# A change to a kernel

A Trainium2 kernel in Tile. Each change is traced through the code before it is run; then its result is given, and at the end why.

## The inputs

From the reference program:

~~~python
kernel_name = 'mk_prb_d2_jaxref_r8_0c3c84'
~~~

The reference program's inputs, by name, type and shape:

~~~text
L0_attn_x: float32 [8, 512, 128]
L0_attn_Q: float32 [64, 128, 16]
L0_attn_K: float32 [64, 128, 16]
L0_attn_V: float32 [64, 128, 16]
L0_attn_W: float32 [128, 64, 16]
L0_ffn_router_weight: float32 [32, 128]
L0_ffn_e_score_bias: float32 [32]
L0_ffn_gate_up_proj: float32 [32, 128, 128]
L0_ffn_down_proj: float32 [32, 128, 64]
L0_ffn_shared_gate_w: float32 [128, 128]
L0_ffn_shared_up_w: float32 [128, 128]
L0_ffn_shared_down_w: float32 [128, 128]
L1_attn_norm_w: float32 [128]
L1_attn_Wq: float32 [128, 128]
L1_attn_Wk: float32 [128, 64]
L1_attn_Wv: float32 [128, 64]
L1_attn_Wo: float32 [128, 128]
L1_attn_gate: float32 []
L1_attn_log_temperature: float32 []
L1_ffn_qweights: int32 [6, 128, 128]
L1_ffn_scales: float32 [6, 128, 8]
L1_ffn_biases: float32 [6, 128]
L1_ffn_lora_a: float32 [6, 32, 128]
L1_ffn_lora_b: float32 [6, 128, 32]
L1_ffn_ln_gamma: float32 [3, 128]
L1_ffn_ln_beta: float32 [3, 128]
~~~

## The kernel

This version passes the check below. Parts that the changes do not touch are left out, as marked.

~~~python
import math
from contextlib import ExitStack, contextmanager
import concourse.bass as bass
import concourse.tile as tile
from concourse import mybir
from concourse._compat import with_exitstack
from concourse.masks import make_causal_mask, make_identity
F32 = mybir.dt.float32
I32 = mybir.dt.int32
AF = mybir.ActivationFunctionType
ALU = mybir.AluOpType
AX = mybir.AxisListType
P = 128
B, L, D = 8, 512, 128
NT = L // P
TT = B * NT
LN_EPS = 1e-5
H0, DK0 = 16, 64
NPAIR = H0 // 2
# ... lines 20 to 22 left out
H1, KV1, DK1 = 4, 2, 32
RMS_EPS = 1e-6
L2_EPS2 = 1e-24
NBLK, GROUP, RANK = 3, 16, 32
MASKED = -1.0e30
HUGE = 3.0e38
@with_exitstack
def kernel_body(ctx: ExitStack, tc: tile.TileContext, a: dict, out: bass.AP):
    nc = tc.nc
    const = ctx.enter_context(tc.tile_pool(name="const", bufs=1))
    work = ctx.enter_context(tc.tile_pool(name="work", bufs=2))
    small = ctx.enter_context(tc.tile_pool(name="small", bufs=6))
    banks = {}
    @contextmanager
    def psum(**bufs):
        assert sum(bufs.values()) <= 8
        with tc.tile_pool(name="ps", bufs=1, space=bass.MemoryType.PSUM) as pool:
            outer, banks["pool"], banks["bufs"] = dict(banks), pool, bufs
            yield
            banks.clear()
            banks.update(outer)
    def bank(tag, name):
        return banks["pool"].tile([P, 512], F32, tag=tag, name=name, bufs=banks["bufs"][tag])
    def bank_a(name):
        return bank("a", name)
    def bank_b(name):
        return bank("b", name)
    def bank_c(name):
        return bank("c", name)
    x_b, x_in = [], a["x"].rearrange("b (t p) d -> b p t d", p=P)
    for b in range(B):
        t = const.tile([P, NT, D], F32, name=f"x_{b}", tag=f"x_{b}")
        nc.sync.dma_start(out=t, in_=x_in[b])
        x_b.append(t)
    def load(name, shape, src, dtype=F32, pool=const, eng=None):
# ... lines 58 to 64 stand in the diff
    wv = load("wv", [P, H0 * DK0], a["V"], pool=w0)
    wz = load("wz", [P, NPAIR, D], a["W"].rearrange("(c p) d -> p c d", p=P), pool=w0)
    wr = load("wr", [P, E], a["router"], pool=w0)
    ebias = load("ebias", [P, E], a["ebias"].partition_broadcast(P), pool=w0)
    wsgu = load("wsgu", [P, 2, P], a["shared_gu"], pool=w0)
    wsd = load("wsd", [P, D], a["shared_down"], pool=w0)
    norm_w = load("norm_w", [P, 1], a["norm_w"])
    wqkv_in = load("wqkv", [P, 256], a["wqkv"])
    wo = load("wo", [P, D], a["wo"])
    gate = load("gate", [P, 1], a["gate"].partition_broadcast(P))
    logt = load("logt", [P, 1], a["logt"].partition_broadcast(P))
    qw = load("qw", [P, 2 * NBLK, D], a["qweights"].rearrange("n o d -> o n d"), I32)
    qs = load("qs", [P, 2 * NBLK, D // GROUP], a["scales"].rearrange("n o g -> o n g"))
    la = load("la", [RANK, 2 * NBLK, D], a["lora_a"].rearrange("n r d -> r n d"))
    lbt = load("lbt", [RANK, 2 * NBLK, D], a["lora_b"].rearrange("n r o -> r n o"))
    bias_row = load("bias_row", [1, 2 * NBLK, D], a["biases"].unsqueeze(0))
    bias_col = load("bias_col", [P, 2 * NBLK], a["biases_t"])
    gamma = load("gamma", [P, NBLK], a["gamma"])
    beta = load("beta", [P, NBLK], a["beta"])
    ident = const.tile([P, P], F32, name="ident")
    make_identity(nc, ident)
    mask = const.tile([P, L], F32, name="mask")
    nc.gpsimd.memset(mask, 0.0)
# ... lines 88 to 95 stand in the diff
        if lower is None:
            nc.vector.tensor_scalar(t, src, scale, eps, ALU.mult, ALU.add)
        else:
            nc.vector.tensor_scalar(t, src, scale, lower, ALU.mult, ALU.max)
        nc.gpsimd.tensor_tensor(dst, t, neg_half[:, :n], ALU.pow)
    def ln_stats(rows):
        n = len(rows)
        mv = small.tile([P, n, 2], F32, name="mv", tag="mv")
        for t, r in enumerate(rows):
            st = small.tile([P, 6], F32, name="bn", tag="bn")
            nc.vector.bn_stats(st, r)
            nc.vector.bn_aggr(mv[:, t, :], st)
        rstd = small.tile([P, n], F32, name="rstd", tag="rstd")
        inv_sqrt(rstd, mv[:, :, 1], 1.0, LN_EPS)
        return mv, rstd
    def normalised(dst, src, mv, rstd, t):
        nc.vector.tensor_scalar(
            dst, src, mv[:, t, 0:1], rstd[:, t : t + 1], ALU.subtract, ALU.mult
        )
    def transposed(dst, src, copy):
        ps = bank_b("tp")
# ... lines 117 to 161 stand in the diff
    for b in range(B):
        mv, rstd = ln_stats([x_b[b][:, t, :] for t in range(NT)])
        xn = work.tile([P, NT, D], F32, name="xn", tag="xn", bufs=2)
        for t in range(NT):
            normalised(xn[:, t, :], x_b[b][:, t, :], mv, rstd, t)
        xt = w0.tile([P, L], F32, name=f"xnT_{b}", tag=f"xnT_{b}")
        transposed(xt, xn, nc.scalar.copy)
        xnT.append(xt)
    comb = w0.tile([P, TT, E], F32, name="comb")
    with tc.tile_pool(name="route", bufs=1) as rp:
        ex = rp.tile([P, TT, E], F32, name="ex")
        half = TT // 2
        for g in range(2):
            lg = bank_b("lg").rearrange("p (t e) -> p t e", e=E)
            for t in range(half):
                b, tb = divmod(g * half + t, NT)
                nc.tensor.matmul(
                    lg[:, t, :], lhsT=xnT[b][:, tb * P : (tb + 1) * P], rhs=wr,
                    start=True, stop=True,
                )
            mx = rp.tile([P, half], F32, name="mx", tag="mx", bufs=2)
            nc.vector.tensor_reduce(mx, lg, AX.X, ALU.max)
            nc.vector.tensor_tensor(
                ex[:, g * half : (g + 1) * half, :], lg,
                mx[:, :, None].to_broadcast([P, half, E]), ALU.subtract,
            )
        nc.scalar.activation(ex, ex, AF.Exp)
        rs = rp.tile([P, TT], F32, name="rs")
        nc.vector.tensor_reduce(rs, ex, AX.X, ALU.add)
        nc.vector.reciprocal(rs, rs)
        rw = rp.tile([P, TT, E], F32, name="rw")
        nc.vector.tensor_tensor(rw, ex, rs[:, :, None].to_broadcast([P, TT, E]), ALU.mult)
        cor = rp.tile([P, TT, E + 2], F32, name="cor")
        nc.gpsimd.memset(cor, NEG_PAD)
        nc.vector.tensor_tensor(
            cor[:, :, :E], rw, ebias[:, None, :].to_broadcast([P, TT, E]), ALU.add
# ... lines 198 to 206 left out
        nc.vector.tensor_tensor(rw, rw, ex, ALU.mult)
        ts = rp.tile([P, TT], F32, name="ts")
        nc.vector.tensor_reduce(ts, rw, AX.X, ALU.add)
        nc.vector.tensor_scalar_max(ts, ts, 1e-12)
        nc.vector.reciprocal(ts, ts)
        nc.vector.tensor_tensor(comb, rw, ts[:, :, None].to_broadcast([P, TT, E]), ALU.mult)
    stage.close()
    STEPS = ((3,), (2, 0), (1,))
    N0 = B * NPAIR
    load_of = {"dve": 0.0, "act": 0.0}
    def evacuate(dst, src, n, scale=None):
        dve, act = 0.16 + n * 1.04e-3, 0.2 + n * 0.75e-3
        if load_of["dve"] + dve <= load_of["act"] + act:
            load_of["dve"] += dve
            if scale is None:
                nc.vector.tensor_copy(dst, src)
            else:
                nc.vector.tensor_scalar_mul(dst, src, scale)
        else:
            load_of["act"] += act
            if scale is None:
                nc.scalar.copy(dst, src)
            else:
                nc.scalar.mul(dst, src, scale)
    sums = tc.tile_pool(name="sums", bufs=1, space=bass.MemoryType.DRAM)
    with (
        tc.tile_pool(name="att0", bufs=2) as ap,
        sums as dram,
        psum(s=3, t=2, y=1, m=2),
        tc.manual_schedule(),
    ):
        qk, vals, probs, pts, ssums, yts, scores = {}, {}, {}, {}, {}, {}, {}
        def project_qk(n, which):
            b, c = divmod(n, NPAIR)
            ps = bank("m", "qk_ps")
            w = (wq, wk)[which]
            nc.tensor.matmul(
                ps, lhsT=w[:, c * P : (c + 1) * P], rhs=xnT[b], start=True, stop=True
            )
            t = ap.tile([P, L], F32, name="qkT", tag=f"qkT{which}")
            evacuate(t, ps, L, None if which else 1.0 / D)
            qk[n, which] = t
        def project_v(b, g, t):
            if t == 0:
                vals[b, g] = ap.tile([P, NT, 512], F32, name="vs", tag="vs")
            ps = bank("m", "v_ps")
            nc.tensor.matmul(
                ps, lhsT=xnT[b][:, t * P : (t + 1) * P], rhs=wv[:, g * 512 : (g + 1) * 512],
                start=True, stop=True,
            )
            evacuate(vals[b, g][:, t, :], ps, 512)
        def spans(step):
            off = 0
            for i in STEPS[step]:
                yield i, off, (i + 1) * P
                off += (i + 1) * P
        def scores_of(n, step):
            qT, kT = qk[n, 0], qk[n, 1]
            sc = [bank("s", "sc") for _ in range(2)]
            for i, off, w in spans(step):
                for j in range(2):
                    r = slice(j * DK0, (j + 1) * DK0)
                    nc.tensor.matmul(
                        sc[j][:, off : off + w], lhsT=qT[r, i * P : (i + 1) * P],
                        rhs=kT[r, :w], start=True, stop=True,
                    )
            neg = ap.tile([P, 2, L], F32, name="neg", tag="neg")
            nmax = small.tile([P, 4], F32, name="nmax", tag="nmax")
            for k, (i, off, w) in enumerate(spans(step)):
                for j in range(2):
                    nc.vector.tensor_tensor_reduce(
                        out=neg[:, j, off : off + w], in0=sc[j][:, off : off + w],
                        in1=mask[:, L - w :], scale=-1.0, scalar=HUGE, op0=ALU.add,
                        op1=ALU.min, accum_out=nmax[:, 2 * k + j : 2 * k + j + 1],
                    )
                    load_of["dve"] += 0.24 + w * 1.06e-3
            scores[n, step] = neg, nmax
        def exponentials(n, step):
            b, c = divmod(n, NPAIR)
            if (c, step) == (0, 0):
                ssums[b] = ap.tile([P, 2, NPAIR, NT], F32, name="ssum", tag="ssum")
            neg, nmax = scores.pop((n, step))
            pr = ap.tile([P, 2, L], F32, name="pr", tag="pr")
            for k, (i, off, w) in enumerate(spans(step)):
                for j in range(2):
                    nc.scalar.activation(
                        pr[:, j, off : off + w], neg[:, j, off : off + w], AF.Exp,
                        bias=nmax[:, 2 * k + j : 2 * k + j + 1], scale=-1.0,
                        accum_out=ssums[b][:, j, c, i : i + 1],
                    )
                    load_of["act"] += 0.46 + w * 0.86e-3
            probs[n, step] = pr
        def transposes(n, step):
            if step == 0:
                pts[n] = ap.tile([P, 2, 4 * NT, P], F32, name="pT", tag="pT")
            pr, pt = probs.pop((n, step)), pts[n]
            blocks = 2 if step == 2 else 4
            first = STEPS[step][0]
            tp = [bank("t", "pt_ps") for _ in range(1 if step == 2 else 2)]
            for j in range(2):
                ps, at = (tp[0], j * 2) if step == 2 else (tp[j], 0)
                for k in range(blocks):
                    nc.tensor.transpose(
                        ps[:, (at + k) * P : (at + k + 1) * P], pr[:, j, k * P : (k + 1) * P],
                        ident,
                    )
                if step != 2:
                    evacuate(
                        pt[:, j, first :: NT, :], ps.rearrange("p (k q) -> p k q", q=P), 512
                    )
            if step == 2:
                evacuate(
                    pt[:, :, first : first + 2 * NT : NT, :],
                    tp[0].rearrange("p (j k q) -> p j k q", j=2, q=P), 512,
                )
        def values(n):
            b, c = divmod(n, NPAIR)
            pt, vs = pts.pop(n), vals[b, c // 4]
            y = bank("y", "yps")
            for k, lo, hi, i in ((0, 1, 4, 1), (0, 14, 15, 0), (1, 5, 8, 1), (2, 10, 12, 2), (3, 15, 16, 3)):
                for j in range(2):
                    h = (2 * c + j) % 8
                    nc.tensor.matmul(
                        y[j * DK0 : (j + 1) * DK0, i * P : (i + hi - lo) * P],
                        lhsT=vs[:, k, h * DK0 : (h + 1) * DK0],
                        rhs=pt[:, j, lo:hi, :].rearrange("p s q -> p (s q)"),
                        start=(lo == 1), stop=(k == NT - 1),
                    )
            yts[n] = ap.tile([P, L], F32, name="yT", tag="yT", bufs=12)
            evacuate(yts[n], y, L)
        def divisors(b):
            rinv = ap.tile([P, 2 * NPAIR * NT], F32, name="rinv", tag="rinv")
            nc.vector.reciprocal(rinv, ssums.pop(b).rearrange("p j c i -> p (j c i)"))
            ps = bank("m", "rT_ps")
            nc.tensor.transpose(ps[: 2 * NPAIR * NT, :P], rinv, ident)
            rT = ap.tile([2 * NPAIR * NT, P], F32, name="rT", tag="rT")
            nc.vector.tensor_copy(rT, ps[: 2 * NPAIR * NT, :P])
            rows = dram.tile([2, NPAIR * NT * P], F32, name=f"rows_{b}", tag=f"rows_{b}")
            nc.sync.dma_start(out=rows.rearrange("j (r q) -> (j r) q", q=P), in_=rT)
            rb = ap.tile([P, NPAIR, L], F32, name="rb", tag="rb", bufs=1)
# ... lines 347 to 351 left out
            for c in range(NPAIR):
                yt = yts[b * NPAIR + c]
                nc.gpsimd.tensor_tensor(yt, yt, rb[:, c, :], ALU.mult)
        def output(b):
            z = bank("m", "z").rearrange("p (t d) -> p t d", d=D)
            for t in range(NT):
                for c in range(NPAIR):
                    nc.tensor.matmul(
                        z[:, t, :], lhsT=yts[b * NPAIR + c][:, t * P : (t + 1) * P],
                        rhs=wz[:, c, :], start=(c == 0), stop=(c == NPAIR - 1),
                    )
            for c in range(NPAIR):
                del yts[b * NPAIR + c]
            nc.vector.scalar_tensor_tensor(x_b[b], z, 1.0 / H0, x_b[b], ALU.mult, ALU.add)
            load_of["dve"] += 0.75
        def other(tick):
            n, k = divmod(tick, 3)
            b, c = divmod(n, NPAIR)
# ... lines 370 to 374 left out
            elif b + 1 < B:
                project_v(b + 1, 0, c - 4)
            if b > 0 and (c, k) == (3, 0):
                output(b - 1)
# ... lines 379 to 382 left out
        scores_of(0, 0)
        for tick in range(3 * N0 + 3):
            if tick + 1 < 3 * N0:
                scores_of(*divmod(tick + 1, 3))
            if tick < 3 * N0:
                exponentials(*divmod(tick, 3))
            if 0 < tick <= 3 * N0:
                transposes(*divmod(tick - 1, 3))
            if tick < 3 * N0:
                other(tick)
            if tick >= 4 and (tick - 4) % 3 == 0:
                n = (tick - 4) // 3
                values(n)
# ... lines 396 to 407 stand in the diff
                acc = bank_c("acc")[:, :D]
                for g in range(4):
                    gs = slice(g * 512, (g + 1) * 512)
                    g_ps = bank_a("g_ps")
                    nc.tensor.matmul(g_ps, lhsT=tok, rhs=wgu[:, 0, gs], start=True, stop=True)
                    u_ps = bank_a("u_ps")
                    nc.tensor.matmul(u_ps, lhsT=tok, rhs=wgu[:, 1, gs], start=True, stop=True)
                    hm = mp.tile([P, 8, I_E], F32, name="hm", tag="hm")
                    hf = hm.rearrange("p e i -> p (e i)")
                    nc.scalar.activation(hf, g_ps, AF.Silu)
                    ce = comb[:, b * NT + t, g * 8 : (g + 1) * 8]
                    nc.gpsimd.tensor_tensor(
                        hm, hm, ce[:, :, None].to_broadcast([P, 8, I_E]), ALU.mult
                    )
                    nc.vector.tensor_tensor(hf, hf, u_ps, ALU.mult)
                    hT = mp.tile([P, 512], F32, name="hT", tag="hT")
                    transposed(
                        hT, hf.rearrange("p (c f) -> p c f", f=P),
                        nc.vector.tensor_copy if g % 2 else nc.scalar.copy,
                    )
                    for c in range(4):
                        nc.tensor.matmul(
                            acc, lhsT=hT[:, c * P : (c + 1) * P], rhs=wdn[:, 4 * g + c, :],
                            start=(g == 0 and c == 0), stop=False,
                        )
                s_ps = bank_a("s_ps")
                nc.tensor.matmul(
                    s_ps[:, :256], lhsT=tok, rhs=wsgu.rearrange("p k f -> p (k f)"),
                    start=True, stop=True,
                )
                sh = mp.tile([P, P], F32, name="sh", tag="sh")
                nc.scalar.activation(sh, s_ps[:, :P], AF.Silu)
                nc.vector.tensor_tensor(sh, sh, s_ps[:, P:256], ALU.mult)
                sT_ps = bank_b("sT_ps")
                nc.tensor.transpose(sT_ps[:, :P], sh, ident)
                sT = mp.tile([P, P], F32, name="sT", tag="sT")
# ... lines 444 to 591 stand in the diff
    from concourse.bass_utils import run_bass_kernel_spmd
    i = {k: np.asarray(v) for k, v in inputs.items()}
    gu = i["L0_ffn_gate_up_proj"].reshape(E, 2, I_E, D)
    laid = {
        "x": i["L0_attn_x"],
        "Q": i["L0_attn_Q"].transpose(1, 2, 0).reshape(D, -1),
        "K": i["L0_attn_K"].transpose(1, 2, 0).reshape(D, -1),
        "V": i["L0_attn_V"].transpose(1, 2, 0).reshape(D, -1),
        "W": i["L0_attn_W"].transpose(2, 1, 0).reshape(-1, D),
        "router": i["L0_ffn_router_weight"].T,
        "ebias": i["L0_ffn_e_score_bias"],
# ... lines 603 to 606 left out
        "norm_w": i["L1_attn_norm_w"].reshape(D, 1),
        "wqkv": np.concatenate([i["L1_attn_Wq"], i["L1_attn_Wk"], i["L1_attn_Wv"]], 1),
        "wo": i["L1_attn_Wo"],
        "gate": i["L1_attn_gate"].reshape(1),
        "logt": i["L1_attn_log_temperature"].reshape(1),
# ... lines 612 to 617 left out
        "gamma": i["L1_ffn_ln_gamma"].T,
        "beta": i["L1_ffn_ln_beta"].T,
# ... lines 620 to 622 left out
    for name, v in laid.items():
        v = np.ascontiguousarray(v)
        arrays[f"in_{name}"] = v
        args[name] = nc.dram_tensor(
            f"in_{name}", v.shape, mybir.dt.from_np(v.dtype), kind="ExternalInput"
        ).ap()
    out = nc.dram_tensor("out_0", (B, L, D), F32, kind="ExternalOutput").ap()
# ... lines 630 to 633 left out
~~~

## The check

Each version is built for the chip and then run in the instruction-level simulator with its race detector on. The run must end, and the outputs must be finite and agree with the reference within bounds. A version can fail by a data race, a semaphore race, a deadlock, NaN or inf, wrong values, a read of memory that it has not written, or a refusal by the build. The simulator fills memory that was never written with NaN and refuses most reads of bytes that still belong to an earlier tile. Tile gives a tile its slot at its first write; tiles of one tag take their slots in the order in which the code first writes them, while other ready work may be reordered; a deadlock over slots is found when the kernel is built.

## Change 1, to the kernel above

~~~diff
--- before.py
+++ after.py
@@ -58,7 +58,7 @@
         t = pool.tile(shape, dtype, name=f"{name}_sb", tag=f"{name}_sb", bufs=1)
         (eng or nc.scalar).dma_start(out=t, in_=src)
         return t
-    layer0 = ExitStack()
+    layer0, layer1 = ExitStack(), ExitStack()
     w0 = layer0.enter_context(tc.tile_pool(name="w0", bufs=1))
     wq = load("wq", [P, H0 * DK0], a["Q"], pool=w0)
     wk = load("wk", [P, H0 * DK0], a["K"], pool=w0)
@@ -88,8 +88,6 @@
     make_causal_mask(nc, mask[:, L - P :], MASKED)
     neg_half = const.tile([P, 32], F32, name="neg_half")
     nc.gpsimd.memset(neg_half, -0.5)
-    ones_row = const.tile([1, P], F32, name="ones_row")
-    nc.gpsimd.memset(ones_row, 1.0)
     def inv_sqrt(dst, src, scale, eps, lower=None):
         n = src.free_size()
         t = small.tile([P, n], F32, name="isq", tag="isq")
@@ -117,45 +115,6 @@
         for t in range(NT):
             nc.tensor.transpose(ps[:, t * P : (t + 1) * P], src[:, t, :], ident)
         copy(dst, ps)
-    def attention(heads, y, work):
-        nh, dv = len(heads), y.shape[2] // len(heads)
-        yps = bank_c("yps").rearrange("p (i j v) -> p i j v", i=NT, j=nh)
-        ssum = small.tile([P, NT, nh], F32, name="ssum", tag="ssum")
-        for i in range(NT):
-            n = (i + 1) * P
-            for j, (qT, kT, v) in enumerate(heads):
-                sc = bank_a("sc")
-                nc.tensor.matmul(
-                    sc[:, :n], lhsT=qT[:, i * P : n], rhs=kT[:, :n], start=True, stop=True
-                )
-                neg = work.tile([P, L], F32, name="neg", tag="neg")
-                nmax = small.tile([P, 1], F32, name="nmax", tag="nmax")
-                nc.vector.tensor_tensor_reduce(
-                    out=neg[:, :n], in0=sc[:, :n], in1=mask[:, L - n :], scale=-1.0,
-                    scalar=HUGE, op0=ALU.add, op1=ALU.min, accum_out=nmax,
-                )
-                pr = work.tile([P, L], F32, name="pr", tag="pr")
-                nc.scalar.activation(
-                    pr[:, :n], neg[:, :n], AF.Exp, bias=nmax, scale=-1.0,
-                    accum_out=ssum[:, i, j : j + 1],
-                )
-                pt_ps = bank_b("pt_ps")
-                for k in range(i + 1):
-                    ks = slice(k * P, (k + 1) * P)
-                    nc.tensor.transpose(pt_ps[:, ks], pr[:, ks], ident)
-                pt = work.tile([P, L], F32, name="pt", tag="pt")
-                nc.vector.tensor_copy(pt[:, :n], pt_ps[:, :n])
-                for k in range(i + 1):
-                    nc.tensor.matmul(
-                        yps[:, i, j, :], lhsT=pt[:, k * P : (k + 1) * P], rhs=v(k),
-                        start=(k == 0), stop=(k == i),
-                    )
-        rinv = small.tile([P, NT, nh], F32, name="rinv", tag="rinv")
-        nc.vector.reciprocal(rinv, ssum)
-        nc.vector.tensor_tensor(
-            y.rearrange("p i (j v) -> p i j v", j=nh), yps,
-            rinv[:, :, :, None].to_broadcast([P, NT, nh, dv]), ALU.mult,
-        )
     stage = ExitStack()
     stage.enter_context(psum(b=4))
     xnT = []
@@ -396,12 +355,129 @@
                 if n % NPAIR == NPAIR - 1:
                     divisors(n // NPAIR)
         output(B - 1)
-    with tc.tile_pool(name="moe", bufs=3) as mp, psum(a=4, b=2, c=2):
+    xnT1 = [None] * B
+    w1 = ctx.enter_context(tc.tile_pool(name="w1", bufs=1, side="right"))
+    pp = layer1.enter_context(tc.tile_pool(name="prep1", bufs=1, side="right"))
+    heads1, vals1, scores, probs, pts, ssums, yts = {}, {}, {}, {}, {}, {}, {}
+    nqk = H1 + KV1
+    def transposed1(src, name, pool, bufs=1):
+        ps = bank("m", "tp")
+        for t in range(NT):
+            nc.tensor.transpose(ps[:, t * P : (t + 1) * P], src[:, t, :], ident)
+        dst = pool.tile([P, L], F32, name=name, tag=name, bufs=bufs)
+        evacuate(dst, ps, L)
+        return dst
+    def prepared(b):
+        mv = small.tile([P, NT, 2], F32, name="mv1", tag="mv1")
+        for t in range(NT):
+            st = small.tile([P, 6], F32, name="bn", tag="bn")
+            nc.vector.bn_stats(st, x_b[b][:, t, :])
+            nc.vector.bn_aggr(mv[:, t, :], st)
+        load_of["dve"] += 1.8
+        rstd = small.tile([P, NT], F32, name="rstd1", tag="rstd1")
+        inv_sqrt(rstd, mv[:, :, 1], 1.0, LN_EPS)
+        yield
+        xn = pp.tile([P, NT, D], F32, name="xn1", tag="xn1", bufs=2)
+        nc.gpsimd.tensor_tensor(
+            xn, x_b[b], mv[:, :, 0:1].to_broadcast([P, NT, D]), ALU.subtract
+        )
+        nc.gpsimd.tensor_tensor(
+            xn, xn, rstd[:, :, None].to_broadcast([P, NT, D]), ALU.mult
+        )
+        ms = small.tile([P, NT], F32, name="ms", tag="ms")
+        nc.vector.tensor_tensor(ms, mv[:, :, 1], rstd, ALU.mult)
+        nc.vector.tensor_tensor(ms, ms, rstd, ALU.mult)
+        rms = small.tile([P, NT], F32, name="rms", tag="rms")
+        inv_sqrt(rms, ms, 1.0, RMS_EPS)
+        yield
+        xt = xnT1[b] = transposed1(xn, f"xnT1_{b}", w1)
+        nc.gpsimd.tensor_tensor(x_b[b], x_b[b], xn, ALU.add)
+        yield
+        qkv = pp.tile([P, NT, 256], F32, name="qkv", tag="qkv", bufs=3)
+        for t in range(0, NT, 2):
+            ps = bank("m", "qkv_ps").rearrange("p (t f) -> p t f", t=2)
+            for u in range(2):
+                nc.tensor.matmul(
+                    ps[:, u, :], lhsT=xt[:, (t + u) * P : (t + u + 1) * P], rhs=wqkv,
+                    start=True, stop=True,
+                )
+            nc.vector.tensor_tensor(
+                qkv[:, t : t + 2, :], ps,
+                rms[:, t : t + 2, None].to_broadcast([P, 2, 256]), ALU.mult,
+            )
+            load_of["dve"] += 0.69
+        vals1[b] = qkv
+        yield
+        sq = pp.tile([P, NT, nqk * DK1], F32, name="sqk", tag="sqk")
+        nc.gpsimd.tensor_tensor(
+            sq, qkv[:, :, : nqk * DK1], qkv[:, :, : nqk * DK1], ALU.mult
+        )
+        yield
+        s2 = small.tile([P, NT, nqk], F32, name="s2", tag="s2")
+        nc.vector.tensor_reduce(
+            s2, sq.rearrange("p t (h d) -> p t h d", d=DK1), AX.X, ALU.add
+        )
+        load_of["dve"] += 1.0
+        rn = small.tile([P, NT, nqk], F32, name="rn", tag="rn")
+        inv_sqrt(
+            rn.rearrange("p t h -> p (t h)"), s2.rearrange("p t h -> p (t h)"),
+            1.0, None, lower=L2_EPS2,
+        )
+        yield
+        qk = qkv[:, :, : nqk * DK1].rearrange("p t (h d) -> p t h d", d=DK1)
+        nc.vector.tensor_scalar_mul(rn[:, :, :H1], rn[:, :, :H1], tscale)
+        qn = pp.tile([P, NT, H1, DK1], F32, name="qn", tag="qn")
+        nc.gpsimd.tensor_tensor(
+            qn, qk[:, :, :H1], rn[:, :, :H1, None].to_broadcast([P, NT, H1, DK1]), ALU.mult
+        )
+        kn = pp.tile([P, NT, H1, DK1], F32, name="kn", tag="kn")
+        kr = kn.rearrange("p t (g r) d -> p t g r d", g=KV1)
+        for r in range(H1 // KV1):
+            nc.gpsimd.tensor_tensor(
+                kr[:, :, :, r, :], qk[:, :, H1:],
+                rn[:, :, H1:, None].to_broadcast([P, NT, KV1, DK1]), ALU.mult,
+            )
+        yield
+        heads1[b] = [
+            transposed1(t.rearrange("p t h d -> p t (h d)"), name, pp, 2)
+            for t, name in ((qn, "qT1"), (kn, "kT1"))
+        ]
+    PARTS = 8
+    with tc.tile_pool(name="moe", bufs=3) as mp, psum(a=4, b=2, c=1, m=1):
         wgu = load("wgu", [P, 2, E * I_E], a["gate_up"], pool=mp, eng=nc.sync)
         wdn = load(
             "wdn", [P, E // 2, D], a["down"].rearrange("(c p) d -> p c d", p=P), pool=mp,
             eng=nc.sync,
         )
+        wqkv = w1.tile([P, 256], F32, name="wqkv")
+        nc.vector.tensor_scalar_mul(wqkv, wqkv_in, norm_w)
+        tscale = w1.tile([P, 1], F32, name="tscale")
+        nc.scalar.activation(tscale, logt, AF.Exp)
+        row4 = w1.tile([P, NBLK, NT, D], F32, name="row4")
+        first_row = w1.tile([P, P], F32, name="first_row")
+        nc.gpsimd.memset(row4, 0.0)
+        nc.gpsimd.memset(first_row, 0.0)
+        nc.gpsimd.memset(first_row[:1], 1.0)
+        for n in range(NBLK):
+            nc.vector.tensor_copy(
+                row4[:1, n], bias_row[:, 2 * n, None, :].to_broadcast([1, NT, D])
+            )
+        wT = []
+        for n in range(2 * NBLK):
+            w = work.tile([P, D // GROUP, GROUP], F32, name="deq", tag="deq", bufs=2)
+            wf = w.rearrange("p g d -> p (g d)")
+            nc.vector.tensor_scalar(wf, qw[:, n, :], 1.0 / 7.5, -1.0, ALU.mult, ALU.add)
+            nc.vector.tensor_tensor(
+                w, w, qs[:, n, :, None].to_broadcast([P, D // GROUP, GROUP]), ALU.mult
+            )
+            lr = bank_b("lr")
+            nc.tensor.matmul(lr[:, :D], lhsT=lbt[:, n, :], rhs=la[:, n, :], start=True, stop=True)
+            nc.vector.tensor_tensor(wf, wf, lr[:, :D], ALU.add)
+            tp = bank_b("wt_ps")
+            nc.tensor.transpose(tp[:, :D], wf, ident)
+            wt = w1.tile([P, D], F32, name=f"wT_{n}", tag=f"wT_{n}")
+            nc.vector.tensor_copy(wt, tp[:, :D])
+            wT.append(wt)
         for b in range(B):
             for t in range(NT):
                 tok = xnT[b][:, t * P : (t + 1) * P]
@@ -444,148 +520,212 @@
                 nc.scalar.copy(sT, sT_ps[:, :P])
                 nc.tensor.matmul(acc, lhsT=sT, rhs=wsd, start=False, stop=True)
                 nc.vector.tensor_tensor(x_b[b][:, t, :], x_b[b][:, t, :], acc, ALU.add)
+            if b in (4, 6):
+                for _ in prepared(b // 2 - 2):
+                    pass
     layer0.close()
-    ctx.enter_context(psum(a=4, b=2, c=2))
-    w1 = ctx.enter_context(tc.tile_pool(name="w1", bufs=1))
-    wqkv = w1.tile([P, 256], F32, name="wqkv")
-    nc.vector.tensor_scalar_mul(wqkv, wqkv_in, norm_w)
-    tscale = w1.tile([P, 1], F32, name="tscale")
-    nc.scalar.activation(tscale, logt, AF.Exp)
-    row4 = w1.tile([1, NBLK, NT, D], F32, name="row4")
-    for n in range(NBLK):
-        nc.vector.tensor_copy(
-            row4[:, n], bias_row[:, 2 * n, None, :].to_broadcast([1, NT, D])
-        )
-    wT = []
-    for n in range(2 * NBLK):
-        w = work.tile([P, D // GROUP, GROUP], F32, name="deq", tag="deq", bufs=2)
-        wf = w.rearrange("p g d -> p (g d)")
-        nc.vector.tensor_scalar(wf, qw[:, n, :], 1.0 / 7.5, -1.0, ALU.mult, ALU.add)
-        nc.vector.tensor_tensor(
-            w, w, qs[:, n, :, None].to_broadcast([P, D // GROUP, GROUP]), ALU.mult
-        )
-        lr = bank_b("lr")
-        nc.tensor.matmul(lr[:, :D], lhsT=lbt[:, n, :], rhs=la[:, n, :], start=True, stop=True)
-        nc.vector.tensor_tensor(wf, wf, lr[:, :D], ALU.add)
-        tp = bank_b("wt_ps")
-        nc.tensor.transpose(tp[:, :D], wf, ident)
-        wt = w1.tile([P, D], F32, name=f"wT_{n}", tag=f"wT_{n}")
-        nc.vector.tensor_copy(wt, tp[:, :D])
-        wT.append(wt)
-    xnT = []
-    with tc.tile_pool(name="att1", bufs=2) as ap, tc.tile_pool(name="att1w", bufs=4) as aw:
-        for b in range(B):
-            mv, rstd = ln_stats([x_b[b][:, t, :] for t in range(NT)])
-            xn = work.tile([P, NT, D], F32, name="xn", tag="xn", bufs=2)
-            ss = small.tile([P, NT], F32, name="ss", tag="ss")
-            for t in range(NT):
-                normalised(xn[:, t, :], x_b[b][:, t, :], mv, rstd, t)
-                sq = work.tile([P, D], F32, name="sq", tag="sq")
-                nc.scalar.activation(sq, xn[:, t, :], AF.Square, accum_out=ss[:, t : t + 1])
-            rms = small.tile([P, NT], F32, name="rms", tag="rms")
-            inv_sqrt(rms, ss, 1.0 / D, RMS_EPS)
-            xt = w1.tile([P, L], F32, name=f"xnT1_{b}", tag=f"xnT1_{b}")
-            transposed(xt, xn, nc.scalar.copy)
-            xnT.append(xt)
-            nc.gpsimd.tensor_tensor(x_b[b], x_b[b], xn, ALU.add)
-            qkv = ap.tile([P, NT, 256], F32, name="qkv", tag="qkv")
-            for t in range(NT):
-                ps = bank_a("qkv_ps")
-                nc.tensor.matmul(
-                    ps[:, :256], lhsT=xt[:, t * P : (t + 1) * P], rhs=wqkv,
-                    start=True, stop=True,
-                )
-                nc.vector.tensor_scalar_mul(qkv[:, t, :], ps[:, :256], rms[:, t : t + 1])
-            nqk = H1 + KV1
-            qk = qkv[:, :, : nqk * DK1].rearrange("p t (h d) -> p t h d", d=DK1)
-            sq = work.tile([P, NT, nqk * DK1], F32, name="sqk", tag="sqk", bufs=2)
-            nc.gpsimd.tensor_tensor(
-                sq, qkv[:, :, : nqk * DK1], qkv[:, :, : nqk * DK1], ALU.mult
-            )
-            s2 = small.tile([P, NT, nqk], F32, name="s2", tag="s2")
-            nc.vector.tensor_reduce(
-                s2, sq.rearrange("p t (h d) -> p t h d", d=DK1), AX.X, ALU.add
-            )
-            rn = small.tile([P, NT, nqk], F32, name="rn", tag="rn")
-            inv_sqrt(
-                rn.rearrange("p t h -> p (t h)"), s2.rearrange("p t h -> p (t h)"),
-                1.0, None, lower=L2_EPS2,
-            )
-            nc.vector.tensor_scalar_mul(rn[:, :, :H1], rn[:, :, :H1], tscale)
-            qn = ap.tile([P, NT, H1, DK1], F32, name="qn", tag="qn")
-            nc.vector.tensor_tensor(
-                qn, qk[:, :, :H1], rn[:, :, :H1, None].to_broadcast([P, NT, H1, DK1]), ALU.mult
-            )
-            kn = ap.tile([P, NT, H1, DK1], F32, name="kn", tag="kn")
-            kr = kn.rearrange("p t (g r) d -> p t g r d", g=KV1)
-            for r in range(H1 // KV1):
-                nc.vector.tensor_tensor(
-                    kr[:, :, :, r, :], qk[:, :, H1:],
-                    rn[:, :, H1:, None].to_broadcast([P, NT, KV1, DK1]), ALU.mult,
-                )
-            qT = ap.tile([P, L], F32, name="qT1", tag="qT1")
-            transposed(qT, qn.rearrange("p t h d -> p t (h d)"), nc.scalar.copy)
-            kT = ap.tile([P, L], F32, name="kT1", tag="kT1")
-            transposed(kT, kn.rearrange("p t h d -> p t (h d)"), nc.scalar.copy)
-            heads = []
+    with (
+        tc.tile_pool(name="att1", bufs=2) as ap,
+        psum(s=4, t=2, m=2),
+        tc.manual_schedule(),
+    ):
+        def scores_of(b, step):
+            qT, kT = heads1[b]
+            sc = [bank("s", "sc") for _ in range(H1)]
+            for i, off, w in spans(step):
+                for h in range(H1):
+                    r = slice(h * DK1, (h + 1) * DK1)
+                    nc.tensor.matmul(
+                        sc[h][:, off : off + w], lhsT=qT[r, i * P : (i + 1) * P],
+                        rhs=kT[r, :w], start=True, stop=True,
+                    )
+            neg = ap.tile([P, H1, L], F32, name="neg", tag="neg")
+            nmax = small.tile([P, 2 * H1], F32, name="nmax", tag="nmax")
             for h in range(H1):
-                r = slice(h * DK1, (h + 1) * DK1)
-                c0 = (nqk + h * KV1 // H1) * DK1
-                heads.append(
-                    (qT[r, :], kT[r, :], lambda k, c0=c0, qkv=qkv: qkv[:, k, c0 : c0 + DK1])
-                )
-            y = ap.tile([P, NT, D], F32, name="y1", tag="y1")
-            attention(heads, y, aw)
+                for k, (i, off, w) in enumerate(spans(step)):
+                    nc.vector.tensor_tensor_reduce(
+                        out=neg[:, h, off : off + w], in0=sc[h][:, off : off + w],
+                        in1=mask[:, L - w :], scale=-1.0, scalar=HUGE, op0=ALU.add,
+                        op1=ALU.min, accum_out=nmax[:, H1 * k + h : H1 * k + h + 1],
+                    )
+                    load_of["dve"] += 0.24 + w * 1.06e-3
+            scores[b, step] = neg, nmax
+        def exponentials(b, step):
+            if step == 0:
+                ssums[b] = ap.tile([P, NT, H1], F32, name="ssum", tag="ssum")
+            neg, nmax = scores.pop((b, step))
+            pr = ap.tile([P, H1, L], F32, name="pr", tag="pr")
+            for h in range(H1):
+                for k, (i, off, w) in enumerate(spans(step)):
+                    nc.scalar.activation(
+                        pr[:, h, off : off + w], neg[:, h, off : off + w], AF.Exp,
+                        bias=nmax[:, H1 * k + h : H1 * k + h + 1], scale=-1.0,
+                        accum_out=ssums[b][:, i, h : h + 1],
+                    )
+                    load_of["act"] += 0.46 + w * 0.86e-3
+            probs[b, step] = pr
+        def transposes(b, step):
+            if step == 0:
+                pts[b] = ap.tile([P, H1, 4 * NT, P], F32, name="pT", tag="pT")
+            pr, pt = probs.pop((b, step)), pts[b]
+            blocks = 2 if step == 2 else 4
+            first = STEPS[step][0]
+            for h in range(0, H1, 4 // blocks):
+                ps = bank("t", "pt_ps")
+                for k in range(4):
+                    j, kt = divmod(k, blocks)
+                    nc.tensor.transpose(
+                        ps[:, k * P : (k + 1) * P], pr[:, h + j, kt * P : (kt + 1) * P], ident
+                    )
+                if step == 2:
+                    evacuate(
+                        pt[:, h : h + 2, first : first + 2 * NT : NT, :],
+                        ps.rearrange("p (j k q) -> p j k q", j=2, q=P), 512,
+                    )
+                else:
+                    evacuate(
+                        pt[:, h, first :: NT, :], ps.rearrange("p (k q) -> p k q", q=P), 512
+                    )
+        def values(b):
+            pt, qkv = pts.pop(b), vals1.pop(b)
+            rinv = small.tile([P, NT, H1], F32, name="rinv", tag="rinv")
+            nc.vector.reciprocal(rinv, ssums.pop(b))
+            wide = ap.tile([P, NT, H1, DK1], F32, name="wide", tag="wide")
+            nc.gpsimd.tensor_copy(wide, rinv[:, :, :, None].to_broadcast([P, NT, H1, DK1]))
+            y = bank("m", "y1_ps")
+            for k, lo, hi, i in ((0, 1, 4, 1), (0, 14, 15, 0), (1, 5, 8, 1), (2, 10, 12, 2), (3, 15, 16, 3)):
+                for h in range(H1):
+                    c0 = (nqk + h * KV1 // H1) * DK1
+                    nc.tensor.matmul(
+                        y[h * DK1 : (h + 1) * DK1, i * P : (i + hi - lo) * P],
+                        lhsT=qkv[:, k, c0 : c0 + DK1],
+                        rhs=pt[:, h, lo:hi, :].rearrange("p s q -> p (s q)"),
+                        start=(lo == 1), stop=(k == NT - 1),
+                    )
+            rT = transposed1(wide.rearrange("p t h d -> p t (h d)"), "rT1", ap)
             yT = ap.tile([P, L], F32, name="yT1", tag="yT1")
-            transposed(yT, y, nc.scalar.copy)
-            z = bank_c("z1").rearrange("p (t d) -> p t d", d=D)
+            nc.vector.tensor_tensor(yT, y, rT, ALU.mult)
+            load_of["dve"] += 0.69
+            yts[b] = yT
+        def output(b):
+            yT = yts.pop(b)
+            z = bank("m", "z1").rearrange("p (t d) -> p t d", d=D)
             for t in range(NT):
                 nc.tensor.matmul(
                     z[:, t, :], lhsT=yT[:, t * P : (t + 1) * P], rhs=wo, start=True, stop=True
                 )
             nc.vector.scalar_tensor_tensor(x_b[b], z, gate, x_b[b], ALU.mult, ALU.add)
+            load_of["dve"] += 0.75
+        slots = {}
+        for b in range(2, B):
+            for part in range(PARTS):
+                slots.setdefault(8 * b - 17 - b % 2 + 2 * part, []).append(b)
+        ahead = {b: prepared(b) for b in range(2, B)}
+        def advance(slot):
+            for b in slots.pop(slot, ()):
+                next(ahead[b], None)
+        advance(-1)
+        scores_of(0, 0)
+        for tick in range(3 * B + 3):
+            b, k = divmod(tick, 3)
+            slot = 8 * b + 3 * k
+            if tick + 1 < 3 * B:
+                scores_of(*divmod(tick + 1, 3))
+            advance(slot)
+            if tick < 3 * B:
+                exponentials(b, k)
+            if 0 < tick <= 3 * B:
+                transposes(*divmod(tick - 1, 3))
+            advance(slot + 1)
+            if b > 0 and k == 1:
+                values(b - 1)
+            if b > 0 and k == 2:
+                output(b - 1)
+            if k < 2:
+                advance(slot + 2)
+        assert not slots
+    layer1.close()
     out_t = out.rearrange("b (t p) d -> b p t d", p=P)
-    with tc.tile_pool(name="ffn1", bufs=3) as fp:
-        for b in range(B):
-            hT = xnT[b]
-            for n in range(NBLK):
-                y_ps = bank_a("y_ps")
-                yv = y_ps.rearrange("p (t d) -> p t d", d=D)
+    with (
+        tc.tile_pool(name="ffn1", bufs=3) as fp,
+        psum(y=3, t=3, o=2),
+        tc.manual_schedule(),
+    ):
+        hidden = dict(enumerate(xnT1))
+        state = {}
+        def linear(n, b):
+            y_ps = bank("y", "y_ps")
+            yv = y_ps.rearrange("p (t d) -> p t d", d=D)
+            nc.tensor.matmul(
+                y_ps, lhsT=first_row, rhs=row4[:, n].rearrange("p t d -> p (t d)"),
+                start=True, stop=False,
+            )
+            for t in range(NT):
                 nc.tensor.matmul(
-                    y_ps, lhsT=ones_row, rhs=row4[:, n].rearrange("p t d -> p (t d)"),
-                    start=True, stop=False,
+                    yv[:, t, :], lhsT=hidden[b][:, t * P : (t + 1) * P], rhs=wT[2 * n],
+                    start=False, stop=(t == NT - 1),
                 )
-                for t in range(NT):
-                    nc.tensor.matmul(
-                        yv[:, t, :], lhsT=hT[:, t * P : (t + 1) * P], rhs=wT[2 * n],
-                        start=False, stop=(t == NT - 1),
-                    )
-                mv, rstd = ln_stats([yv[:, t, :] for t in range(NT)])
-                yn = fp.tile([P, NT, D], F32, name="yn", tag="yn")
-                for t in range(NT):
+            mv, rstd = ln_stats([yv[:, t, :] for t in range(NT)])
+            nmr = small.tile([P, NT], F32, name="nmr", tag="nmr")
+            nc.vector.scalar_tensor_tensor(
+                nmr, mv[:, :, 0], -1.0, rstd, ALU.mult, ALU.mult
+            )
+            load_of["dve"] += 2.2
+            state[n, b] = yv, mv, rstd, nmr
+        def norm(n, b):
+            yv, mv, rstd, nmr = state[n, b]
+            yn = fp.tile([P, NT, D], F32, name="yn", tag="yn")
+            for t in range(NT):
+                if load_of["dve"] + 0.4 <= load_of["act"] + 0.5:
+                    load_of["dve"] += 0.4
                     normalised(yn[:, t, :], yv[:, t, :], mv, rstd, t)
-                gT = fp.tile([P, L], F32, name="gT", tag="gT")
-                transposed(
-                    gT, yn,
-                    lambda dst, ps, n=n: nc.scalar.activation(
-                        dst, ps, AF.Gelu, bias=beta[:, n : n + 1], scale=gamma[:, n : n + 1]
-                    ),
+                else:
+                    load_of["act"] += 0.5
+                    nc.scalar.activation(
+                        yn[:, t, :], yv[:, t, :], AF.Identity, bias=nmr[:, t : t + 1],
+                        scale=rstd[:, t : t + 1],
+                    )
+            state[n, b] = yn
+        def gelu(n, b):
+            yn = state[n, b]
+            ps = bank("t", "yn_ps")
+            for t in range(NT):
+                nc.tensor.transpose(ps[:, t * P : (t + 1) * P], yn[:, t, :], ident)
+            gT = fp.tile([P, L], F32, name="gT", tag="gT")
+            nc.scalar.activation(
+                gT, ps, AF.Gelu, bias=beta[:, n : n + 1], scale=gamma[:, n : n + 1]
+            )
+            load_of["act"] += 0.8
+            state[n, b] = gT
+        def summed(n, b):
+            o_ps = bank("o", "o_ps")
+            nc.tensor.matmul(o_ps, lhsT=wT[2 * n + 1], rhs=state.pop((n, b)), start=True, stop=True)
+            hN = fp.tile([P, L], F32, name="hN", tag="hN", bufs=B + 2)
+            nc.vector.scalar_tensor_tensor(
+                hN, o_ps, bias_col[:, 2 * n + 1 : 2 * n + 2], hidden[b], ALU.add, ALU.add
+            )
+            load_of["dve"] += 0.7
+            hidden[b] = hN
+        def stored(b):
+            ps = bank("t", "fin")
+            for t in range(NT):
+                nc.tensor.transpose(
+                    ps[:, t * P : (t + 1) * P], hidden[b][:, t * P : (t + 1) * P], ident
                 )
-                o_ps = bank_c("o_ps")
-                nc.tensor.matmul(o_ps, lhsT=wT[2 * n + 1], rhs=gT, start=True, stop=True)
-                hN = fp.tile([P, L], F32, name="hN", tag="hN")
-                nc.vector.scalar_tensor_tensor(
-                    hN, o_ps, bias_col[:, 2 * n + 1 : 2 * n + 2], hT, ALU.add, ALU.add
-                )
-                hT = hN
-            ps = bank_b("fin")
-            for t in range(NT):
-                nc.tensor.transpose(ps[:, t * P : (t + 1) * P], hT[:, t * P : (t + 1) * P], ident)
             o = fp.tile([P, NT, D], F32, name="o", tag="o")
             nc.vector.tensor_tensor(
                 o.rearrange("p t d -> p (t d)"), ps, x_b[b].rearrange("p t d -> p (t d)"), ALU.add
             )
+            load_of["dve"] += 0.7
             nc.sync.dma_start(out=out_t[b], in_=o)
+        items = [(n, b) for n in range(NBLK) for b in range(B)]
+        parts = (linear, norm, gelu, summed)
+        for tick in range(len(items) + 4):
+            for lag, part in enumerate(parts):
+                if 0 <= tick - lag < len(items):
+                    part(*items[tick - lag])
+            if 0 <= tick - 4 - 2 * B < B:
+                stored(tick - 4 - 2 * B)
 def kernel(**inputs):
     import numpy as np
     import concourse.bacc as bacc
~~~

### Trace

1. The diff in order.
- `layer1` is added beside `layer0`. `ones_row` and `attention` go.
- `w1` and `prep1` open on the right side, with `transposed1` and the generator `prepared(b)`: tags xn1 (2), qkv (3), sqk, qn, kn, and qT1/kT1 (2), using bank "m".
- The moe phase takes psum a=4,b=2,c=1,m=1. Weight preparation moves in, `row4` and `first_row` become 128 partitions, and `prepared(0)` and `prepared(1)` run after b=4 and b=6.
- Layer 1 attention becomes a tick pipeline with psum s=4,t=2,m=2 under `manual_schedule`, with a `slots` table for `prepared(2..7)`.
- The feed-forward becomes a tick pipeline with psum y=3,t=3,o=2.

2. Bias rows. Who writes partitions 1..127 of `row4`? `nc.gpsimd.memset(row4, 0.0)` covers them, and the copies fill `row4[:1, n]`. `first_row` is zeroed, then row 0 is set to 1. The K=128 product is therefore the bias row. It starts the bank with `start=True` over 512 columns, and the four following matmuls add. `ones_row` has no reader left in the printed new code.

3. Moe phase. `acc` has one bank: its next first matmul waits for the DVE add into `x_b`, which depends only on earlier matmuls. Bank "m" has one slot. In `prepared`, each "m" tile is written and evacuated before the next one. `wqkv` and `tscale` are written before b=4. `x_b[0]` and `x_b[1]` are complete by then. PSUM sums to 8 banks.

4. Space in attention 1, in bytes per partition.
- const: x 16384, wqkv 1024, wo 512, qw 3072, qs 192, la/lbt/bias_row 9216, ident 512, mask 2048, neg_half 128, six small tiles 192, giving 33280.
- work: xn 4096 + deq 1024 = 5120.
- small: per buffer nine tags at 32, isq/s2/rn at 96, rinv 64 = 640, times 6 = 3840.
- w1: 1024+32+6144+512+3072+16384 = 27168.
- prep1: 4096+12288+3072+2048+2048+4096+4096 = 31744.
- att1: neg 16384, pr 16384, pT 65536, ssum 128, wide 4096, rT1 2048, yT1 4096 = 108672.
- The total is 209824 against about 208 KiB, the usable size the Trainium skill's SBUF page gives. It fits by about 3,000.

5. Layout of `values`. Step 0 fills s = 3,7,11,15; step 1 fills 2,6,10 and 14 (the i=0 block); step 2 fills 1,5. The runs 1:4, 14:15, 5:8, 10:12, 15:16 read just those. Each head writes its own quadrant h*32. The `start=True` run writes columns 128..511 and clears the quadrant's bits, so the i=0 run without start overwrites columns 0..127, as the Trainium skill's PSUM page states. `rT` has the same (h d) rows as `y`. The values are sound.

6. Slot table, `8 * b - 17 - b % 2 + 2 * part`.
- b=2: -1,1,3,5,7,9,11,13.
- b=3: 6,8,10,12,14,16,18,20.
- b=4: 15..29. b=7: 38..52.
- Ticks offer 8b, 8b+1, 8b+2 (k=0), 8b+3..8b+5 (k=1), 8b+6 and 8b+7 (k=2), so every slot is visited.
- Are heads ready for the scores? `heads1[2]` is made at slot 13, tick 4, while `scores_of(2, 0)` is issued in tick 5. `heads1[7]` is made at slot 52, tick 19, and its scores are issued in tick 20. That closes.

7. Does the `qkv` tag, `bufs=3`, hold? The tile is made in the fourth `next` (part 3), and its last reader is `values(b)` through `lhsT=qkv[:, k, c0 : c0 + DK1]`.
- qkv 0 and 1 are written in moe, and qkv 2 at slot 5 (tick 1 or 2; 5 = 3+2, which is tick 1). All three slots are now full.
- qkv 3 is written at slot 12. Slot 12 is `advance(slot + 1)` with slot = 11, so b=1, k=1, tick 4.
- In that tick the code runs `advance(slot + 1)` and only afterwards `if b > 0 and k == 1: values(b - 1)`, which is `values(0)`. Thus qkv 3's first write stands before the last reader of qkv 0.

8. Could the scheduler or the independence of the queues let `values(0)` pass?
- Before its multiply, `prepared(3)` issues matmuls into `bank("m", "qkv_ps")`. There are two such tiles, t=0 and t=2, and m has two slots.
- The multiply that reads the t=0 tile is `nc.vector.tensor_tensor(qkv[:, t : t + 2, :], ps, ...)`. It writes qkv 3, so it waits for the release of qkv 0.
- That release needs the `values(0)` matmuls, and they write `y = bank("m", "y1_ps")`. This is the third "m" tile, and tiles of one tag are first written in code order. It needs the slot of the t=0 `qkv_ps`, which is freed only by the blocked multiply.
- The cycle is: multiply into qkv 3 → `values(0)` → "m" slot → the same multiply. Reordering other ready work does not open it. In code order the DVE is also blocked before `nc.vector.reciprocal(rinv, ...)`.

9. Is an earlier release of qkv 0 possible? Its readers are `sq`, `qn`, `kn` and the four heads of `values(0)`, and the V columns from 192 up are read nowhere else. Even b escapes: b=4 has part 3 at slot 21 = 19+2, after `values(1)`. Odd b=5 repeats the pattern at slot 28, before `values(2)`.

10. Remaining places.
- qT1/kT1 (2 buffers): heads 2 are written in tick 4, and heads 0 are last read by `scores_of(0, 2)`, issued in tick 1. pT, neg and pr are each consumed before their second successor.
- Feed-forward: item k is summed at tick k+3. hN with 10 buffers has a slot for item k at the latest once item k-10's tile is released, last read when item k-2 is summed. `stored` runs in ticks 20..27 of 28, one tick after the last `summed` of each b. These close.

11. Forecast. The space sum, slot coverage, written bits and feed-forward all close. The fault met first is the slot cycle of step 8, which holds on every schedule: three `qkv` buffers, with batch 3's first write placed before `values(0)`, tied by the two "m" banks. A deadlock over slots should be reported when the kernel is built.

Verdict before the run: it deadlocks (chance of passing: 4 in 100).

### Result

The version deadlocked.

~~~text
DeadlockException: Deadlock detected!
Tile qkv_10354 (needed by I-10358, InstTensorTensor from kernel.py::404) is waiting for a slot of tag 'qkv' (without tag= or offset=, a tile's tag is its name) of pool 'prep1' (bufs=3); all of that tag's slots are held by qkv_10165, qkv_8864, qkv_9640.
Tile y1_ps_10367 (needed by I-10368, InstMatmult from kernel.py::599) is waiting for a slot of tag 'm' of pool 'ps' (bufs=2); all of that tag's slots are held by qkv_ps_10355, qkv_ps_10359.
If the tiles on a line above must be live at the same time, raise bufs= for their tag or give some of them another tag.
  line 770, in kernel: with tile.TileContext(nc) as tc:
~~~

## Trying a fix

Steps 7 and 8 found this fault. `qkv_10354` is batch 3's tile, held off by batches 0 to 2 in the three `prep1` slots; `qkv_ps_10355` and `qkv_ps_10359` fill the two `m` banks, so `y1_ps_10367` of `values(0)` gets none.

~~~diff
--- before.py
+++ after.py
@@ -637,7 +637,7 @@
             if 0 < tick <= 3 * B:
                 transposes(*divmod(tick - 1, 3))
-            advance(slot + 1)
             if b > 0 and k == 1:
                 values(b - 1)
+            advance(slot + 1)
             if b > 0 and k == 2:
                 output(b - 1)
~~~

Odd batch b writes its qkv at slot 8(b-2)+4, now just after `values(b - 3)` in the same tick; even batches write one slot later. The probability blocks for `values` are complete a tick earlier, and both `m` tiles it takes are read within the call. Space stays at 209824 bytes, whereas a fourth qkv buffer of 4096 would exceed the spare of about 3,000. Heads keep their ticks. A race or value error hidden by the failed build remains the risk. Chance of passing: 88 in 100.

The patched version passed the check.

The run confirms that the build orders every instruction and that the check passes; the patched version was not run on a chip. The patch cures the fault with no added buffer. It gives up only the code position of the fourth and eighth parts of odd batches ahead of `values(b - 1)`. The repeats at batches 5 and 7 close by the same move. The 209824 bytes still assume that left-out lines add no tile.

## Why change 1 failed

A slot is taken at first write, in code order within a tag, as the check's text says. So a tile's reuse must stand after the last reader of the tile that it replaces, or that reader must not wait for the blocked work, be it for a result of it, for a slot that it holds, for a tile that comes after one of the same tag that it has yet to write, or, under `manual_schedule`, because it or something it needs is written behind the blocked work on the same engine. Before the change one loop iteration made each `qkv` and ran its attention before the next iteration made another.

On a chip. The build stops while the instructions are being ordered, so no program exists and nothing reaches a chip.

The trace in hindsight. Steps 7 and 8 decided the case, and they hold. Recounted and standing: slots 5, 12, 21 and 28, and the 28 feed-forward ticks. The result settles step 8's question whether the scheduler could let `values(0)` pass; it could not. Step 9's repeat at batch 5 was not reached by the first run. It is the same fault, and the patched version does not have it, since `values(2)` now stands ahead of slot 28. Step 4's byte total rests on left-out lines: it assumes that they add no tile to `const`, `work` or `small`. The deadlock does not depend on it.

To carry over. When preparation of a later batch is interleaved with consumption of earlier ones, find the tick at which each rotating tag's reused slot is first written and check that its last reader stands earlier in the code. If it does not, check whether that reader, or something it needs, waits for the blocked work, be it for a result, for its turn behind it on an engine under `manual_schedule`, for a tile that comes after one of the same tag that the blocked work has yet to write or, as with the two "m" banks here, for a slot of another tag that the blocked work already holds.
